# Gated cross-attention followed by a gated feed-forward with low-rank expert terms

A Trainium2 kernel in raw Bass, and a series of changes to it. Each change is traced through the code, then its result is given.

The kernel handles 16 batch rows of 100 tokens: it normalises `x`, projects queries in four chunks of four batches, projects keys and values per batch, and forms softmax attention with the row maxima taken head by head. Many operands are split into high and low float32r parts, so that products are summed from several matmul terms in PSUM. SP and GpSimd queues load and restack data, the tensor engine runs projections, scores and transposes, the scalar engine does exponentials and PSUM copies, and the vector engine does row maxima, low parts and residual additions. A feed-forward stage over four chunks then accumulates in `pY`, is copied to `fo`, transposed into `ps[6]` and `ps[7]`, and added into `xs` before the stores to `out`. Every cross-engine order is an explicit semaphore count, such as `dve_s`, `pe_b2`, `d_fo`, `pe_out` and `f_out`.

## The inputs

The reference program's inputs, by name, type and shape:

~~~text
x: float32 [16, 100, 256]
ctx_1024: float32 [16, 361, 256]
g_xattn: float32 [1]
g_ffn: float32 [1]
L0_xattn_Wq: float32 [256, 256]
L0_xattn_bq: float32 [256]
L0_xattn_Wk: float32 [256, 256]
L0_xattn_bk: float32 [256]
L0_xattn_Wv: float32 [256, 256]
L0_xattn_bv: float32 [256]
L0_xattn_Wh: float32 [256, 256]
L0_xattn_bh: float32 [256]
L0_ffn_norm_w: float32 [256]
L0_ffn_w1: float32 [1024, 256]
L0_ffn_w3: float32 [1024, 256]
L0_ffn_w2: float32 [256, 1024]
L0_ffn_gate_w: float32 [8, 256]
L0_ffn_a1: float32 [8, 16, 256]
L0_ffn_b1: float32 [8, 1024, 16]
L0_ffn_a3: float32 [8, 16, 256]
L0_ffn_b3: float32 [8, 1024, 16]
L0_ffn_a2: float32 [8, 16, 1024]
L0_ffn_b2: float32 [8, 256, 16]
~~~

## The kernel

This version passes the check below. Parts that the changes do not touch are left out, as marked.

~~~python
from contextlib import ExitStack
import concourse.bass as bass
from concourse import mybir
ALU = mybir.AluOpType
ACT = mybir.ActivationFunctionType
F32 = mybir.dt.float32
F32R = mybir.dt.float32r
U32 = mybir.dt.uint32
I32 = mybir.dt.int32
AX = mybir.AxisListType
B, S, D = 16, 100, 256
T, TP = 361, 362
H, DH = 16, 16
KT = D // 128
NQ = 4
T0 = [0, 121, 241]
TW = [121, 120, 120]
NT = len(T0)
UN = NQ * NT
VW = DH + 1
CS = 4 * S
NC = B // 4
E_, R, F = 8, 16, 1024
FT = F // 128
ER = E_ * R
LN_EPS, RMS_EPS = 1e-5, 1e-6
def spread(ap, axis, n):
    return ap.broadcast_to([n if i == axis else w for i, w in enumerate(ap.shape)])
def program(nc, x, ctxT, g_x, g_f, wqT, bq, wkT, bk, wvT, bv, whT, bh,
            norm_w, w1T, w3T, w2T, agT, b1T, b3T, a2T, b2T, out):
    es = ExitStack()
    with es:
        sb = lambda n, s, d=F32: es.enter_context(nc.sbuf_tensor(n, s, d))
        sem = lambda n: es.enter_context(nc.semaphore(n))
        o_dram = nc.dram_tensor("o_dram", [B, H * S, DH], F32, kind="Internal").ap()
        v_dram = nc.dram_tensor("v_dram", [H * S, DH], F32, kind="Internal").ap()
        q_dram = nc.dram_tensor("q_dram", [2, 128, NC, 4 * KT * S], F32, kind="Internal").ap()
# ... lines 38 to 66 left out
        with ExitStack() as early:
            sb0 = lambda n, s, d=F32: early.enter_context(nc.sbuf_tensor(n, s, d))
# ... lines 69 to 74 left out
        with ExitStack() as whole:
            w1, w3, b1s, b3s, a2 = [whole.enter_context(nc.sbuf_tensor(n, sh, F32)) for n, sh in shapes[0:5]]
            whole.enter_context(nc.sbuf_tensor("ag_gap", shapes[5][1], F32))
            ag, w2 = [whole.enter_context(nc.sbuf_tensor(n, sh, F32)) for n, sh in shapes[5:7]]
# ... lines 79 to 83 left out
        sba = lambda n, s, d=F32: mid.enter_context(nc.sbuf_tensor(n, s, d))
# ... lines 85 to 88 left out
        KS, QS = [None] * 3, [None] * 3
# ... lines 90 to 131 left out
        with ExitStack() as half:
            zt = half.enter_context(nc.sbuf_tensor("zt", [ER, 2, CS], F32))
# ... lines 134 to 139 left out
        ps = [es.enter_context(nc.psum_tensor(f"bank{i}", [128, 512], F32)) for i in range(8)]
# ... lines 141 to 149 left out
        LAST = NC * FT - 1
        TERMS = ((0, 0), (1, 0), (0, 1))
# ... lines 152 to 166 left out
        QD = 6 * 16
# ... lines 168 to 178 left out
        def stacked(per, b, buf):
            return per * (b // 3 + 1)
        block = es.enter_context(nc.Block())
        def wait(eng, name, value):
            s = m[name] if isinstance(name, str) else name
            if isinstance(value, int) and value <= 0:
                return
            eng.wait_ge(s, value)
        STEPS = range(-2, B + 2)
# ... lines 188 to 194 left out
        def _(sp):
            def x_load(c):
                sp.dma_start(xs[:, 4 * c:4 * c + 4, :], x[4 * c:4 * c + 4].rearrange("b s d -> s b d")).then_inc(x_in[c], 16)
# ... lines 198 to 212 left out
            def body(i):
                if i == -2:
                    for hl in range(2):
                        sp.wait_ge(m[("q_h", "q_l")[hl]], KT)
                        sp.dma_start(q_dram[hl, :, 0, 0:KT * S], qn[:, 0, hl, 0].rearrange("p j s -> p (j s)").bitcast(F32)).then_inc(q_first, 16)
                    sp.wait_ge(m["act_kh"], KT)
                    k_stack(0, 0)
                    sp.wait_ge(m["zero"], 3)
                    sp.wait_ge(q_first, 32)
                    src = q_dram[0].rearrange("(g o p) c s -> o p g c s", g=4, o=2)
                    for row in (0, 64):
                        for odd in range(2):
                            sp.dma_start(QS[0][row + DH * odd:row + DH * odd + DH, :, odd, :, :].rearrange("p g j s -> p g (j s)").bitcast(F32),
                                         src[odd][:, :, 0, 0:KT * S]).then_inc(qs0, 16)
                    for g in range(1, 4):
                        k_stack(0, g)
                    sp.wait_ge(m["q_l"], 2 * KT)
                    for hl in range(2):
                        sp.dma_start(q_dram[hl, :, 0, KT * S:], qn[:, 0, hl, 1:].rearrange("p b j s -> p (b j s)").bitcast(F32)).then_inc(q_out[0], 16)
                if i == -1:
                    sp.wait_ge(m["q_l"], 3 * KT)
                    for hl in range(2):
                        sp.dma_start(q_dram[hl, :, 1, :], qn[:, 1, hl].rearrange("p b j s -> p (b j s)").bitcast(F32)).then_inc(q_out[1], 16)
                    sp.wait_ge(m["act_kh"], KT * 2)
                    for g in range(2):
                        k_stack(1, g)
                    for g in range(2, 4):
                        k_stack(1, g)
                    sp.dma_start(v_dram.rearrange("(h s) d -> h s d", h=H), spread(bv.rearrange("(h o d) -> h o d", h=H, o=1), 1, S)).then_inc(m["w_in"], 16)
                    sp.dma_start(wh[:], whT).then_inc(m["w_in"], 16)
                if has_k(i) and i >= 0:
                    wait(sp, "pe_st", i * UN)
                    sp.wait_ge(m["pe_s"], i * H + H)
                    sp.wait_ge(m["act_kh"], KT * (i + 3))
                    k_stack(i + 2, 0)
                if has_k(i) and i >= 0:
                    for g in range(1, 4):
                        k_stack(i + 2, g)
                if has_o(i):
                    wait(sp, "dve_on", i)
                    sp.dma_start(o_dram[i - 1].rearrange("(h s) d -> s h d", h=H), on[:]).then_inc(m["xo"], 16)
                if i == 0:
                    sp.wait_ge(m["w_in"], 2 * 16)
                    sp.dma_start(xr[:], v_dram.rearrange("(r c) d -> r (c d)", c=H)).then_inc(m["xi"], 16)
                if has_o(i):
                    wait(sp, "xo", 16 * i)
                    wait(sp, "pe_onT", i)
                    sp.dma_start(xr[:], o_dram[i - 1].rearrange("(r c) d -> r (c d)", c=H)).then_inc(m["xi"], 16)
            second_halves = ((w1[:, :, hi_half], w1T[:, :, hi_half]), (w3[:, :, hi_half], w3T[:, :, hi_half]), (b1s[:, hi_half], b1T[:, hi_half]),
                             (b3s[:, hi_half], b3T[:, hi_half]), (a2[:, hi_f], a2T[:, hi_f]), (w2[:, hi_f], w2T[:, hi_f]))
            for i in STEPS:
                body(i)
                if i == B - 1:
                    for dst, src in second_halves:
                        sp.dma_start(dst, src).then_inc(m["fw2_in"], 16)
            for b in range(0, B, 2):
                sp.wait_ge(m["f_out"], b // 2 + 1)
                sp.dma_start(out[b:b + 2].rearrange("b s d -> s b d"), xs[:, b:b + 2, :]).then_inc(m["done"], 16)
            sp.wait_ge(m["done"], 16 * (B // 2))
        @block.gpsimd
        def _(pool):
            nc.gpsimd.memset(ident[:], 0.0).then_inc(m["ident_ok"], 1)
            pool.wait_ge(m["ident_ok"], 1)
            nc.gpsimd.affine_select(out=ident[:], in_=ident[:], compare_op=ALU.not_equal, fill=1.0, base=0,
                                    pattern=[[-1, 128]], channel_multiplier=1).then_inc(m["ident_ok"], 1)
            nc.gpsimd.iota(erow_i[:], pattern=[[0, 1]], base=0, channel_multiplier=1).then_inc(m["iota_ok"], 1)
            for n in range(3):
                nc.gpsimd.memset(QS[n][:].bitcast(F32), 0.0).then_inc(m["zero"], 1)
            def low_w(w):
                pool.wait_ge(m["wkv_h"], w + 1)
                nc.gpsimd.tensor_tensor(wkv[:, w, 1], wst[:, w], wkv[:, w, 0].bitcast(F32), ALU.subtract).then_inc(m["wkv_l"], 1)
            def ctx_low(b):
                if b == 1:
                    pool.wait_ge(m["ctx_ha"], 1)
                else:
                    pool.wait_ge(m["ctx_h"], b if b else 1)
                nc.gpsimd.tensor_tensor(cth[:, b % 2, 1], craw[:, b % 2], cth[:, b % 2, 0].bitcast(F32), ALU.subtract).then_inc(m["ctx_l"], 1)
            def q_load(b, row, hl):
                src = q_dram[hl].rearrange("(g o p) c s -> o p g c s", g=4, o=2)[:, :, :, b // 4, b % 4 * KT * S:(b % 4 + 1) * KT * S]
                for odd in range(2):
                    pool.dma_start(QS[b % 3][row + DH * odd:row + DH * odd + DH, :, odd, :, :].rearrange("p g j s -> p g (j s)").bitcast(F32),
                                   src[odd]).then_inc(qst[b % 3], 16)
            def ctx_load(b):
                wait(pool, "ctx_l", b - 1)
                pool.dma_start(craw[:, b % 2, :, 0:T], ctxT[b]).then_inc(ctx_sw[b % 2], 16)
            def k_stack_low(b):
                pool.wait_ge(m["dve_kl"], KT * b + KT)
                for g in range(4):
                    pool.dma_start(KS[b % 3][64:96, g, :, :].rearrange("p j t -> p (j t)").bitcast(F32),
                                   kn[32 * g:32 * g + 32, b % 2, 1, :, :].rearrange("p j t -> p (j t)").bitcast(F32)).then_inc(klst[b % 3][g], 16)
            late = ((w1[:, :, lo_half], w1T[:, :, lo_half]), (w3[:, :, lo_half], w3T[:, :, lo_half]), (w2[:, lo_f], w2T[:, lo_f]),
                    (b1s[:, lo_half], b1T[:, lo_half]), (b3s[:, lo_half], b3T[:, lo_half]), (a2[:, lo_f], a2T[:, lo_f]), (ag[:], agT), (b2s[:], b2T))
            def late_load(n):
                if n == 0:
                    pool.wait_ge(q_out[0], 64)
                    pool.wait_ge(q_out[1], 64)
                dst, src = late[n]
                pool.dma_start(dst, src).then_inc(m["fw_in"], 16)
            ctx_low(0)
            low_w(0)
            low_w(1)
            pool.wait_ge(m["zero"], 3)
            pool.wait_ge(q_first, 32)
            src = q_dram[1].rearrange("(g o p) c s -> o p g c s", g=4, o=2)
            for odd in range(2):
                pool.dma_start(QS[0][32 + DH * odd:32 + DH * odd + DH, :, odd, :, :].rearrange("p g j s -> p g (j s)").bitcast(F32),
                               src[odd][:, :, 0, 0:KT * S]).then_inc(qst[0], 16)
            k_stack_low(0)
            ctx_low(1)
            ctx_load(2)
            def body(i):
                if i >= -1 and i + 4 < B:
                    ctx_load(i + 4)
                if i == -1:
                    k_stack_low(1)
                if i >= -1 and has_k(i):
                    wait(pool, "pe_st", i * UN)
                    wait(pool, q_out[((i + 2) // 4) % 2], 32 * ((i + 2) // 8 + 1))
                    q_load(i + 2, 0, 0)
                    q_load(i + 2, 32, 1)
                    q_load(i + 2, 64, 0)
                if 2 <= i <= B - 3:
                    pool.wait_ge(m["xn_ok"], B - 2)
                    pool.wait_ge(m["tbh_ok"], 1)
                    for b in range(i - 2, B if i == B - 3 else i - 1):
                        nc.gpsimd.tensor_tensor(xs[:, b, :], xs[:, b, :], tbh[:], ALU.add).then_inc(m["xb_ok"], 1)
                if i >= 0 and has_k(i):
                    wait(pool, "pe_st", i * UN)
                    wait(pool, "pe_s", i * H + H)
                    k_stack_low(i + 2)
                if i >= -1 and has_c(i):
                    ctx_low(i + 3)
                if 0 <= i - 3 < len(late):
                    late_load(i - 3)
                if i == -1:
                    pool.dma_start(bhs[:], spread(bh.rearrange("(o d) -> o d", o=1), 0, S)).then_inc(m["sm_in"], 16)
                    pool.dma_start(gx[:], spread(g_x.rearrange("(o d) -> o d", o=1), 0, 128)).then_inc(m["sm_in"], 16)
                    pool.dma_start(gf[:], spread(g_f.rearrange("(o d) -> o d", o=1), 0, 128)).then_inc(m["sm_in"], 16)
                    pool.dma_start(nw[:], norm_w).then_inc(m["sm_in"], 16)
# ... lines 352 to 358 left out
            def second_u(n, low):
# ... lines 360 to 364 left out
                nc.gpsimd.tensor_tensor((uth, utl)[low][n % 2][:, 2:4], (uTh, uTl)[low][:].bitcast(F32),
                                        spread(md[:].rearrange("p (o s) -> p o s", o=1), 1, 2), ALU.mult).then_inc(m["p_u1"], 1)
            def slot_low(g, slot):
                pool.wait_ge(m["a_awh"], 2 * g + slot + 1)
# ... lines 369 to 396 left out
        def _(act):
# ... lines 398 to 403 left out
            def high_w(w):
                wait(act, ("wk_in", "wv_in")[w], (32, 16)[w])
                nc.scalar.activation(wkv[:, w, 0], wst[:, w], ACT.Copy).then_inc(m["wkv_h"], 1)
            def ctx_high():
                act.wait_ge(ctx_in[1], 16)
                act.wait_ge(m["craw_ok"], 1)
                nc.scalar.activation(cth[:, 1, 0], craw[:, 1], ACT.Copy).then_inc(m["ctx_ha"], 1)
            def ctx_high_of(b):
                act.wait_ge(ctx_sw[b % 2], 16 * (b // 2))
                act.wait_ge(m["pe_v"], NT * (b - 1))
                nc.scalar.activation(cth[:, b % 2, 0], craw[:, b % 2], ACT.Copy).then_inc(m["ctx_h"], 1)
            def turned(n):
                act.wait_ge(m["xnT_t"], n + 1)
                nc.scalar.activation(xnT[:, :, 2 * n * S:2 * (n + 1) * S].rearrange("p k (b s) -> p b k s", b=2),
                                     (pT[2], pO)[n % 2][:, 0:2 * KT * S].rearrange("p (b k s) -> p b k s", b=2, k=KT),
                                     ACT.Copy).then_inc(m["xnT_ok"], 1)
            def q_high(c, j):
                act.wait_ge(m["q_mm"], c * KT + j + 1)
                wait(act, q_out[c % 2], 32 * (c // 2))
                if c == 2:
                    act.wait_ge(q_first, 32)
                nc.scalar.activation(qn[:, c % 2, 0, :, j, :], pT[j][:, 0:CS].rearrange("p (b s) -> p b s", b=4), ACT.Identity, bias=bqs[:, j:j + 1]).then_inc(m["q_h"], 1)
            def q_store(c):
                act.wait_ge(m["q_l"], c * KT + 2 * KT)
                for hl in range(2):
                    act.dma_start(q_dram[hl, :, c, :], qn[:, c % 2, hl].rearrange("p b j s -> p (b j s)").bitcast(F32)).then_inc(q_out[c % 2], 16)
            def k_high(b, j):
                act.wait_ge(m["pe_k"], KT * b + j + 1)
                if j == 0 and b > 1:
                    for g in range(4):
                        wait(act, kst[(b - 2) % 3][g], stacked(32, b - 2, (b - 2) % 3))
                nc.scalar.activation(kn[:, b % 2, 0, j, :], pP[(1, 0)[j]][:, 0:TP], ACT.Identity,
                                     bias=bks[:, j:j + 1]).then_inc(m["act_kh"], 1)
            def v_out(b, t):
                bank = (pS[0], pS[1], pT[2])[t] if b == 0 else pP[1] if b == 1 and t == 1 else pP[0]
                act.wait_ge(m["pe_v"], NT * b + t + 1)
                nc.scalar.activation(va[0:TW[t], b % 3, t, :, 0:DH],
                                     bank[0:TW[t], 0:D].rearrange("p (h d) -> p h d", h=H),
                                     ACT.Copy).then_inc(m["act_v"], 1)
            def row_out(b, half):
                row_copy(b, half)
                row_send(b, half)
            def row_copy(b, half):
                act.wait_ge(m["pe_cT"], 2 * b + half + 1)
                wait(act, ("cr_a", "cr_b")[half], 16 * b)
                nc.scalar.activation(crow[:, half, :], row_bank(b, half)[0:H // 2, 0:S], ACT.Copy).then_inc(m["act_c"], 1)
            def row_send(b, half):
                act.wait_ge(m["act_c"], 2 * b + half + 1)
                act.dma_start(QS[b % 3][96:97, 2 * half:2 * half + 2, :, :, :].rearrange("o a b c d -> o (a b c d)").bitcast(F32),
                              crow[:, half, :].bitcast(F32)).then_inc(m[("cr_a", "cr_b")[half]], 16)
            def expo(b, u):
                n = b * UN + u
                t = u % NT
                act.wait_ge(m["pe_st"], n + 1)
                wait(act, "pe_pv", n - UN + 1)
                nc.scalar.activation(pt[0:TW[t], u, :], pT[u % 3][0:TW[t], 0:CS], ACT.Exp,
                                     scale=float(DH) ** -0.5).then_inc(m["act_e"], 1)
            def normed(c):
                act.wait_ge(m["xnT_t"], 2 * c - 2)
                act.wait_ge(m["nmr_ok"], 3)
                act.wait_ge(m["xn_ok"], 6)
                for b in range(4 * c, 4 * c + 4):
                    nc.scalar.activation(xn[:, b % 8, :], xs[:, b, :], ACT.Identity, bias=nmr[:, b:b + 1],
                                         scale=rstd[:, b:b + 1]).then_inc(m["xn_ok"], 1)
            def rooted(n, b0, b1):
                act.wait_ge(m["st3"], n + 1)
                nc.scalar.activation(rstd[:, b0:b1], rv[:, b0:b1], ACT.Sqrt).then_inc(m["rstd_ok"], 1)
            rooted(0, 0, 4)
            act.wait_ge(m["nmr_ok"], 1)
            for b in range(2, 4):
                nc.scalar.activation(xn[:, b, :], xs[:, b, :], ACT.Identity, bias=nmr[:, b:b + 1], scale=rstd[:, b:b + 1]).then_inc(m["xn1_ok"], 1)
            turned(0)
            turned(1)
# ... lines 477 to 486 left out
            v_out(0, 1)
            v_out(0, 2)
            turned(2)
            turned(3)
            ctx_high()
            q_high(1, 0)
            q_high(1, 1)
            rooted(2, 8, B)
            k_high(1, 0)
            k_high(1, 1)
            normed(2)
            turned(4)
            turned(5)
            q_high(2, 0)
            row_out(0, 0)
            q_high(2, 1)
            v_out(1, 0)
            normed(3)
            v_out(1, 1)
            turned(6)
            turned(7)
            nc.scalar.activation(warm_e[:], nmr[:, 0:1], ACT.Exp).then_inc(m["exp_ok"], 1)
            q_high(3, 0)
            q_high(3, 1)
            v_out(1, 2)
            def w_high(p):
                whole_w, high, low = pieces[p]
                if p == 0:
                    act.wait_ge(m["fw_in"], 8 * 16)
                    act.wait_ge(m["pe_v"], NT * B)
                    act.wait_ge(m["pe_st"], (B - 2) * UN)
                if p == 7:
                    act.wait_ge(m["fw2_in"], 6 * 16)
                nc.scalar.activation(high, whole_w, ACT.Copy).then_inc(m["a_w"], 1)
            def normed_x(n, k):
                b = 4 * n + k
                act.wait_ge(m["nw"], 13 if n < 2 else 26)
                wait(act, "pe_t1", 2 * n)
                nc.scalar.activation(tx[:, k], xs[:, b, :], ACT.Identity, bias=nms[:, b:b + 1], scale=scl[:, b:b + 1]).then_inc(m["a_tx"], 1)
            def tokens_high(n, j):
                act.wait_ge(m["pe_t1"], 2 * n + j + 1)
                if n == 0:
                    act.wait_ge(m["pe_st"], (B - 2) * UN)
                bank = pX[n][j]
                nc.scalar.activation(tth[n % 2][:, j], bank[:, 0:CS], ACT.Copy, scale=nw[:, j:j + 1]).then_inc(m["a_tth"], 1)
            def halves_of_weight(n):
                act.wait_ge(m["d_dm"], n + 1)
                wait(act, "pe_w", n)
                nc.scalar.activation(th[:], dm[:], ACT.Tanh, scale=0.5).then_inc(m["a_th"], 1)
            def u_high(n, a):
                act.wait_ge(m["pe_u"], 2 * n + a + 1)
                nc.scalar.activation(uTh[:, a], bU[n][a][:, 0:CS], ACT.Copy).then_inc(m["a_uh"], 1)
            def silu(g, slot):
                n = 2 * g + slot
# ... lines 541 to 543 left out
            def slot_high(g, slot):
                act.wait_ge(m["d_aw"], 2 * g + slot + 1)
                wait(act, "pe_z", g - 1)
                nc.scalar.activation(awh[:, g % 2, slot], hb[:, slot], ACT.Copy).then_inc(m["a_awh"], 1)
            def sum_high(g):
                act.wait_ge(m["d_aws"], g + 1)
                wait(act, "pe_fy", g - 1)
                nc.scalar.activation(awsh[:, g % 2], aws[:], ACT.Copy).then_inc(m["a_sh"], 1)
            def out_half(c):
                act.wait_ge(m["pe_b2"], 2 * c + 1)
                nc.scalar.activation(fo[:, 0], pY[0][:, 0:CS], ACT.Copy).then_inc(m["a_fo"], 1)
            def body(i):
                b = i + 2
                row_copy(i, 1)
                row_send(i, 1)
                if has_o(i):
                    wait(act, "pe_pv", i * UN)
                    wait(act, "pe_oT", i - 1)
                    nc.scalar.activation(osb[:].rearrange("p q s -> p (q s)"), pO[:, 0:CS], ACT.Copy).then_inc(m["act_o"], 1)
                expo(i, 0)
                k_high(b, 0)
                expo(i, 1)
                k_high(b, 1)
                expo(i, 2)
                expo(i, 3)
                expo(i, 4)
                expo(i, 5)
                wait(act, "pe_pv", i * UN)
                v_out(b, 0)
                expo(i, 6)
                row_copy(i + 1, 0)
                expo(i, 7)
                v_out(b, 1)
                expo(i, 8)
                expo(i, 9)
                row_send(i + 1, 0)
                expo(i, 10)
                expo(i, 11)
                v_out(b, 2)
                if has_c(i):
                    ctx_high_of(i + 3)
                if i == 0:
                    q_store(2)
                    act.wait_ge(m["sm_in"], 4 * 16)
                    nc.scalar.activation(tgx[:], gx[:], ACT.Tanh).then_inc(m["tg_ok"], 1)
                    nc.scalar.activation(tgf[:], gf[:], ACT.Tanh).then_inc(m["tgf_ok"], 1)
                if i == 1:
                    q_store(3)
# ... lines 592 to 621 left out
            def last_step():
                row_copy(B - 1, 1)
                act.wait_ge(m["pe_pv"], (B - 1) * UN)
                act.wait_ge(m["pe_oT"], B - 2)
                nc.scalar.activation(osb[:].rearrange("p q s -> p (q s)"), pO[:, 0:CS], ACT.Copy).then_inc(m["act_o"], 1)
                row_send(B - 1, 1)
                w_high(6)
# ... lines 629 to 649 left out
            act.wait_ge(m["pe_oT"], B - 1)
            nc.scalar.activation(osb[:].rearrange("p q s -> p (q s)"), pO[:, 0:CS], ACT.Copy).then_inc(m["act_o"], 1)
            for g in range(NC * FT):
                c, f = g // FT, g % FT
# ... lines 654 to 671 left out
                if g < LAST:
                    sum_high(g)
                if more and f == 2:
                    tokens_high(c + 1, 0)
                    tokens_high(c + 1, 1)
                if more and f == 4:
                    u_high(c + 1, 0)
                    u_high(c + 1, 1)
            out_half(NC - 1)
        @block.vector
        def _(dve):
            nc.vector.memset(nmax[:], 0.0).then_inc(m["nm_ok"], 1)
            nc.vector.memset(va[:, :, :, :, DH:VW], 1.0).then_inc(m["va_ok"], 1)
            nc.vector.memset(craw[:, :, :, T:TP], 0.0).then_inc(m["craw_ok"], 1)
            nc.vector.memset(KS[0][96:97].bitcast(F32), 1.0).then_inc(m["ones"], 1)
            def ctx_high(b):
                if b == 0:
                    dve.wait_ge(ctx_in[0], 16)
                else:
                    dve.wait_ge(ctx_sw[b % 2], 16 * (b // 2))
                    dve.wait_ge(m["pe_v"], NT * (b - 1))
                nc.vector.tensor_copy(cth[:, b % 2, 0], craw[:, b % 2]).then_inc(m["ctx_h"], 1)
            def stat(c):
                dve.wait_ge(x_in[c], 16)
                for b in range(4 * c, 4 * c + 4):
                    if b == 2:
                        dve.wait_ge(x_half, 16)
                    nc.vector.bn_stats(stats[:, b, :], xs[:, b, :]).then_inc(m["st0"], 1)
            def spread_of(n, b0, b1):
                dve.wait_ge(m["st0"], b1)
                for b in range(b0, b1):
                    nc.vector.bn_aggr(mv[:, b, :], stats[:, b, :]).then_inc(m["st1"], 1)
                dve.wait_ge(m["st1"], b1)
                nc.vector.tensor_scalar(rv[:, b0:b1], mv[:, b0:b1, 1], LN_EPS, None, ALU.add).then_inc(m["st2"], 1)
                dve.wait_ge(m["st2"], n + 1)
                nc.vector.reciprocal(rv[:, b0:b1], rv[:, b0:b1]).then_inc(m["st3"], 1)
            def shift_of(n, b0, b1):
                dve.wait_ge(m["rstd_ok"], n + 1)
                nc.vector.scalar_tensor_tensor(nmr[:, b0:b1], mv[:, b0:b1, 0], -1.0, rstd[:, b0:b1], ALU.mult, ALU.mult).then_inc(m["nmr_ok"], 1)
                dve.wait_ge(m["nmr_ok"], n + 1)
            def normed(b0, b1):
                for b in range(b0, b1):
                    nc.vector.tensor_scalar(xn[:, b % 8, :], xs[:, b, :], rstd[:, b:b + 1], nmr[:, b:b + 1],
                                            ALU.mult, ALU.add).then_inc(m["xn_ok"], 1)
            def q_low(c, j, r=slice(0, 4)):
                dve.wait_ge(m["q_h"], c * KT + j + 1)
                nc.vector.scalar_tensor_tensor(qn[:, c % 2, 1, r, j, :], pT[j][:, r.start * S:r.stop * S].rearrange("p (b s) -> p b s", b=r.stop - r.start),
                                               bqs[:, j:j + 1], qn[:, c % 2, 0, r, j, :].bitcast(F32),
                                               ALU.add, ALU.subtract).then_inc(m["q_l"], 1)
            def k_low(b, j):
                dve.wait_ge(m["act_kh"], KT * b + j + 1)
                if j == 0 and b > 1:
                    for g in range(4):
                        wait(dve, klst[(b - 2) % 3][g], stacked(16, b - 2, (b - 2) % 3))
                nc.vector.scalar_tensor_tensor(kn[:, b % 2, 1, j, :], pP[(1, 0)[j]][:, 0:TP], bks[:, j:j + 1],
                                               kn[:, b % 2, 0, j, :].bitcast(F32), ALU.add, ALU.subtract).then_inc(m["dve_kl"], 1)
            def variance(b):
                dve.wait_ge(m["dve_x1"], b + 1)
                nc.vector.bn_stats(stats[:, b, :], xs[:, b, :]).then_inc(m["g0"], 1)
                dve.wait_ge(m["g0"], b + 1)
                nc.vector.bn_aggr(mv[:, b, :], stats[:, b, :]).then_inc(m["g1"], 1)
            def root(group, k):
                r = slice(group * (B // 2), (group + 1) * (B // 2))
# ... lines 735 to 836 left out
            def out_half(c):
                dve.wait_ge(m["pe_b2"], 2 * c + 2)
                nc.vector.tensor_copy(fo[:, 1], pY[1][:, 0:CS]).then_inc(m["d_fo"], 1)
            def added(c, pair):
                dve.wait_ge(m["pe_out"], 2 * c + pair + 1)
                xb = xs[:, 4 * c + 2 * pair:4 * c + 2 * pair + 2, :].rearrange("p b d -> p (b d)")
                nc.vector.scalar_tensor_tensor(xb, ps[6 + pair][0:S, 0:2 * D], tgf[0:S, :], xb, ALU.mult, ALU.add).then_inc(m["f_out"], 1)
            def shares(i):
                dve.wait_ge(m["pe_oT"], i)
                o3 = pP[1][0:S, :].rearrange("p (h c) -> p h c", c=32)
                nc.vector.reciprocal(rz[:].rearrange("p (h o) -> p h o", o=1), o3[:, :, DH:VW]).then_inc(m["dve_rz"], 1)
            def quotient(i):
# ... lines 849 to 851 left out
                nc.vector.tensor_tensor(on[:], o3[:, :, 0:DH], spread(rz[:].rearrange("p (h o) -> p h o", o=1), 2, DH),
                                        ALU.mult).then_inc(m["dve_on"], 1)
            def turned_o(i):
                dve.wait_ge(m["pe_onT"], i)
                nc.vector.tensor_copy(ot[:].rearrange("p k s -> p (k s)"), pP[1][:, 0:KT * S]).then_inc(m["dve_ot"], 1)
            def first_sum(i):
                dve.wait_ge(m["pe_y"], i)
                wait(dve, "xb_ok", i - 1)
                nc.vector.scalar_tensor_tensor(xs[:, i - 2, :], pP[1][0:S, 0:D], tgx[0:S, :], xs[:, i - 2, :],
                                               ALU.mult, ALU.add).then_inc(m["dve_x1"], 1)
            def head(b, h):
                n = b * H + h
                dve.wait_ge(m["pe_s"], n + 1)
                if h % 8 == 0:
                    wait(dve, "pe_cT", 2 * b - 1 + h // 8)
                pos = h // 4 * 4 + h % 2 * 2 + h % 4 // 2
                nc.vector.tensor_reduce(nmax[:, h // 8, pos % 8:pos % 8 + 1], pS[h % 2][0:S, 0:T], AX.X, ALU.max, negate=True).then_inc(m["dve_s"], 1)
# ... lines 869 to 885 left out
            normed(4, 6)
            k_low(0, 0)
            k_low(0, 1)
            normed(6, 8)
            q_low(0, 0, slice(1, 4))
            q_low(0, 1, slice(1, 4))
            stat(2)
            stat(3)
            q_low(1, 0)
            q_low(1, 1)
            head(0, 0)
            head(0, 1)
            spread_of(2, 8, B)
            head(0, 2)
            head(0, 3)
            shift_of(2, 8, B)
            k_low(1, 0)
            head(0, 4)
            head(0, 5)
            k_low(1, 1)
            head(0, 6)
            head(0, 7)
            q_low(2, 0)
            head(0, 8)
            q_low(2, 1)
            head(0, 9)
            ctx_high(2)
            head(0, 10)
            head(0, 11)
            head(0, 12)
            q_low(3, 0)
            head(0, 13)
            q_low(3, 1)
            head(0, 14)
            head(0, 15)
            def body(i):
                b = i + 2
                head(i + 1, 0)
                head(i + 1, 1)
                head(i + 1, 2)
                head(i + 1, 3)
                k_low(b, 0)
                head(i + 1, 4)
                head(i + 1, 5)
                k_low(b, 1)
                if has_o(i):
                    shares(i)
                head(i + 1, 6)
                head(i + 1, 7)
                if has_o(i):
                    quotient(i)
                head(i + 1, 8)
                head(i + 1, 9)
                head(i + 1, 10)
                head(i + 1, 11)
                if has_y(i):
                    turned_o(i)
                head(i + 1, 12)
                head(i + 1, 13)
                if i == 11:
                    for k in range(3):
                        root(0, k)
                if i == 12:
                    for k in range(7, 10):
                        root(0, k)
                head(i + 1, 14)
                head(i + 1, 15)
                if i == 1:
                    dve.wait_ge(m["pe_y"], 1)
                    dve.wait_ge(m["tg_ok"], 1)
                    nc.vector.tensor_tensor(bhs[:], pP[1][0:S, 0:D], bhs[:], ALU.add).then_inc(m["bh_ok"], 1)
                    dve.wait_ge(m["bh_ok"], 1)
                    nc.vector.tensor_scalar(tbh[:], bhs[:], tgx[0:S, :], None, ALU.mult).then_inc(m["tbh_ok"], 1)
                elif has_y(i) and i < B - 3:
                    first_sum(i)
                if 3 <= i < B - 3:
                    variance(i - 3)
                if i == 11:
                    for k in range(3, 7):
                        root(0, k)
                if i == 12:
                    for k in range(10, 13):
                        root(0, k)
# ... lines 969 to 1065 left out
                if more and f == 6:
                    first_u(c + 1, 1)
                    weights_of_two(c + 1)
            low_rank_last(0)
            slot_low_last()
            low_rank_last(1)
            dve.wait_ge(m["d_zt"], 2 * NC)
            dve.wait_ge(m["pe_b2"], 2 * (NC - 1))
            nc.vector.tensor_tensor(zm[:], zt[:, 0], zt[:, 1], ALU.add).then_inc(m["d_zm"], 1)
            dve.wait_ge(m["pe_b2"], 2 * NC)
            for pair in range(2):
                cs = slice(pair * 2 * S, (pair + 1) * 2 * S)
                nc.vector.tensor_copy(fo[:, 1, cs], pY[1][:, cs]).then_inc(m["d_fo"], 1)
            added(NC - 1, 0)
            added(NC - 1, 1)
        @block.tensor
        def _(pe):
            mm = nc.tensor.matmul
            pe.wait_ge(m["ident_ok"], 2)
            def turn(n):
                if n == 1:
                    pe.wait_ge(m["xn1_ok"], 2)
                else:
                    pe.wait_ge(m["xn_ok"], 2 * n + 2 if n == 0 else 2 * n)
                if n == 2:
                    pe.wait_ge(m["act_v"], 3)
                wait(pe, "xnT_ok", n - 1)
                for k in range(2):
                    for j in range(KT):
                        last = nc.tensor.transpose((pT[2], pO)[n % 2][:, (k * KT + j) * S:(k * KT + j + 1) * S],
                                                   xn[:, (2 * n + k) % 8, j * 128:(j + 1) * 128], ident[0:S, 0:S])
                last.then_inc(m["xnT_t"], 1)
            def q_proj(c, j):
                if j == 0:
                    pe.wait_ge(m["wq_in"], 32)
                    pe.wait_ge(m["xnT_ok"], 2 * c + 2)
                if c:
                    pe.wait_ge(m["q_l"], c * KT + j + 1)
                for k in range(KT):
                    last = mm(pT[j][:, 0:CS], wq[:, k, j * 128:(j + 1) * 128], xnT[:, k, c * CS:(c + 1) * CS],
                              start=k == 0, stop=k == KT - 1)
                last.then_inc(m["q_mm"], 1)
            def k_proj(b, j):
                if j == 0:
                    pe.wait_ge(m["wkv_l"], 1)
                    pe.wait_ge(m["ctx_l"], b + 1)
                k_part(b, j, 0, 6)
# ... lines 1113 to 1119 left out
            def v_proj(b, t):
                v_part(b, t, 0, 6)
# ... lines 1122 to 1129 left out
            def s_head(b, h):
                n = b * H + h
                g, j = h // 4, h % 4 // 2
                if h == 0:
                    if b == 0:
                        pe.wait_ge(qs0, 64)
                    wait(pe, qst[b % 3], stacked(QD, b, b % 3) - (64 if b % 3 == 0 else 0))
                if h % 4 == 0:
                    wait(pe, kst[b % 3][g], stacked(32, b, b % 3))
                    wait(pe, klst[b % 3][g], stacked(16, b, b % 3))
                if b == 0 and h < 2:
                    pe.wait_ge(m["act_v"], h + 1)
                wait(pe, "dve_s", n - 1)
                mm(pS[h % 2][0:S, 0:TP], QS[b % 3][0:96, g, h % 2, j, :], KS[b % 3][0:96, g, j, :],
                   start=True, stop=True).then_inc(m["pe_s"], 1)
# ... lines 1145 to 1152 left out
                row_turn(b, 1)
            def st_unit(b, u):
                n = b * UN + u
                q, t = u // NT, u % NT
                if u == 0:
                    wait(pe, "cr_a", 16 * (b + 1))
                if u == UN // 2:
                    wait(pe, "cr_b", 16 * (b + 1))
                wait(pe, "act_e", n - 2)
                for j in range(KT):
                    last = mm(pT[u % 3][0:TW[t], j * 2 * S:(j + 1) * 2 * S],
                              KS[b % 3][:, q, j, T0[t]:T0[t] + TW[t]],
                              QS[b % 3][:, q, :, j, :], start=True, stop=True)
                last.then_inc(m["pe_st"], 1)
            def pv_unit(b, u):
                n = b * UN + u
                q, t = u // NT, u % NT
                if u == 0:
                    wait(pe, "act_o", b)
# ... lines 1172 to 1318 left out
            def down(g, half):
                c, f = g // FT, g % FT
                ds = slice(half * 128, (half + 1) * 128)
                if f == 0 and c:
                    pe.wait_ge(m[("a_fo", "d_fo")[half]], c)
                if half == 0:
                    if g == 0:
# ... lines 1326 to 1346 left out
                for half in range(2):
                    ds = slice(half * 128, (half + 1) * 128)
                    for t, (hw, hc) in enumerate(TERMS):
                        mm(pY[half][:, 0:CS], (w2h, w2l)[hw][:, FT - 1, ds], (awh, awl)[hc][:, LAST % 2, slot], start=False, stop=False)
            def out_turn_last():
                pe.wait_ge(m["d_wb"], 2 * NC)
                pe.wait_ge(m["a_fo"], NC)
                for k in range(4):
                    nc.tensor.transpose(ps[6 + k // 2][0:S, k % 2 * D:k % 2 * D + 128], fo[:, 0, k * S:(k + 1) * S], ident[:])
                for k in range(4):
                    if k % 2 == 0:
                        pe.wait_ge(m["d_fo"], NC + k // 2)
                    col = k % 2 * D + 128
                    last = nc.tensor.transpose(ps[6 + k // 2][0:S, col:col + 128], fo[:, 1, k * S:(k + 1) * S], ident[:])
                    if k % 2:
                        last.then_inc(m["pe_out"], 1)
            def down_low(c):
                pe.wait_ge(m["d_zm"], c + 1)
                for half in range(2):
                    mm(pY[half][:, 0:CS], b2s[:, half * 128:(half + 1) * 128], zm[:], start=False, stop=True).then_inc(m["pe_b2"], 1)
            def out_turn(c):
                pe.wait_ge(m["a_fo"], c + 1)
                pe.wait_ge(m["d_fo"], c + 1)
                pe.wait_ge(m["d_wb"], 2 * min(c + 2, NC))
                for k in range(4):
                    for half in range(2):
                        col = k % 2 * D + half * 128
                        last = nc.tensor.transpose(ps[6 + k // 2][0:S, col:col + 128], fo[:, half, k * S:(k + 1) * S], ident[:])
                    if k % 2:
                        last.then_inc(m["pe_out"], 1)
            def keep_warm(n):
                pe.wait_ge(m["q_l"], 3 * KT)
                for _ in range(n):
                    nc.tensor.transpose(pT[0][:, 0:128], ident[:], ident[:])
# ... lines 1381 to 1391 left out
            v_proj(0, 2)
            turn(2)
            turn(3)
            q_proj(1, 0)
            q_proj(1, 1)
            s_head(0, 0)
            s_head(0, 1)
            pe.wait_ge(m["dve_kl"], 1)
            k_proj(1, 0)
            keep_warm(3)
            s_head(0, 2)
            s_head(0, 3)
            pe.wait_ge(m["dve_kl"], 2)
            k_proj(1, 1)
            s_head(0, 4)
            keep_warm(4)
            s_head(0, 5)
            keep_warm(4)
            s_head(0, 6)
            keep_warm(3)
            turn(4)
            turn(5)
            keep_warm(4)
            s_head(0, 7)
            q_proj(2, 0)
            s_head(0, 8)
            pe.wait_ge(m["dve_kl"], 3)
            row_turn(0, 0)
            q_proj(2, 1)
            s_head(0, 9)
            pe.wait_ge(m["dve_kl"], 4)
            v_proj(1, 0)
            s_head(0, 10)
            s_head(0, 11)
            pe.wait_ge(m["act_c"], 1)
            v_proj(1, 1)
            s_head(0, 12)
            turn(6)
            turn(7)
            q_proj(3, 0)
            s_head(0, 13)
            q_proj(3, 1)
            s_head(0, 14)
            pe.wait_ge(m["act_v"], 4)
            v_proj(1, 2)
            s_head(0, 15)
            pe.wait_ge(ones_in, 32)
            pe.wait_ge(m["xnT_ok"], 2 * NC)
            pe.wait_ge(m["q_l"], KT * NC + KT)
            def body(i):
                b = i + 2
                s_head(i + 1, 0)
                if i == 0:
                    second_rows(0)
                st_unit(i, 0)
                s_head(i + 1, 1)
                if i == 2:
                    pe.wait_ge(m["tbh_ok"], 1)
# ... lines 1450 to 1621 left out
INPUTS = ("x ctxT g_x g_f wqT bq wkT bk wvT bv whT bh norm_w w1T w3T w2T agT b1T b3T a2T b2T").split()
def kernel(**inputs):
# ... lines 1624 to 1648 left out
    for n in INPUTS:
        arrays[n] = laid[n]
        args.append(nc.dram_tensor(n, laid[n].shape, mybir.dt.from_np(laid[n].dtype), kind="ExternalInput").ap())
    args.append(nc.dram_tensor("y", (B, S, D), F32, kind="ExternalOutput").ap())
# ... lines 1653 to 1656 left out
~~~

## The check

Each version is built for the chip and then run in the instruction-level simulator with its race detector on. The run must end, and the outputs must be finite and agree with the reference within bounds. A version can fail by a data race (a PSUM bank conflict among them), a semaphore race, a deadlock, NaN or inf, wrong values, a read of memory that it has not written, or a refusal by the build. The simulator fills memory that was never written with NaN and refuses most reads of bytes that still belong to an earlier tile.

## Change 1, to the kernel above

~~~diff
--- before.py
+++ after.py
@@ -1406,13 +1406,14 @@
             s_head(0, 4)
             keep_warm(4)
             s_head(0, 5)
-            keep_warm(4)
+            keep_warm(2)
+            turn(4)
             s_head(0, 6)
+            keep_warm(2)
+            s_head(0, 7)
+            keep_warm(2)
+            turn(5)
             keep_warm(3)
-            turn(4)
-            turn(5)
-            keep_warm(4)
-            s_head(0, 7)
             q_proj(2, 0)
             s_head(0, 8)
             pe.wait_ge(m["dve_kl"], 3)
@@ -1422,12 +1423,12 @@
             pe.wait_ge(m["dve_kl"], 4)
             v_proj(1, 0)
             s_head(0, 10)
-            s_head(0, 11)
+            turn(6)
+            turn(7)
             pe.wait_ge(m["act_c"], 1)
             v_proj(1, 1)
+            s_head(0, 11)
             s_head(0, 12)
-            turn(6)
-            turn(7)
             q_proj(3, 0)
             s_head(0, 13)
             q_proj(3, 1)
@@ -1437,7 +1438,6 @@
             s_head(0, 15)
             pe.wait_ge(ones_in, 32)
             pe.wait_ge(m["xnT_ok"], 2 * NC)
-            pe.wait_ge(m["q_l"], KT * NC + KT)
             def body(i):
                 b = i + 2
                 s_head(i + 1, 0)
~~~

On the tensor engine, turn(4) to turn(7) move among the s_head and keep_warm calls, and the wait on q_l before the main body is dropped. Two things are to be checked: whether q_low(3, 0) and q_low(3, 1) have read pT[0] and pT[1] before st_unit overwrites them, and whether turn(6) and turn(7) wait on nothing that needs the later v_proj(1, 1).

`q_low(3, 0)` and `q_low(3, 1)` read `pT[0]` and `pT[1]`; `st_unit(0, 0)` and `st_unit(0, 1)` overwrite them, and their `act_e` wait is at most 0. `body(0)` issues `s_head(1, 0)` first, where n = 16 and `wait(pe, "dve_s", n - 1)` asks for 15, the count of `head(0, 14)`. Both `q_low` calls precede `head(0, 14)` on the vector queue, which the Trainium skill's PSUM page calls strict FIFO. They themselves wait for `q_h` at 7 and 8, so the scalar reads are over too.

`turn(6)` waits for `xn_ok` at 12 and `xnT_ok` at 5, `turn(7)` for 14 and 6. Six early `xn_ok` counts, four from `normed(2)` and four from `normed(3)` make 14, and `turned(5)` makes 6. On the scalar queue these stand ahead of `v_out(1, 1)`, which needs `v_proj(1, 1)`. The `v_out(1, 0)` before `normed(3)` needs `v_proj(1, 0)`, which precedes `turn(6)`. `turn(4)` and `turn(5)` need `normed(2)`, behind `k_high(1, 1)`, whose `k_proj(1, 1)` is still earlier.

Verdict: it passes the check.

Result: the version passed the check.

## Change 2, to the kernel above

~~~diff
--- before.py
+++ after.py
@@ -1353,9 +1353,8 @@
                 pe.wait_ge(m["a_fo"], NC)
                 for k in range(4):
                     nc.tensor.transpose(ps[6 + k // 2][0:S, k % 2 * D:k % 2 * D + 128], fo[:, 0, k * S:(k + 1) * S], ident[:])
+                pe.wait_ge(m["d_fo"], NC)
                 for k in range(4):
-                    if k % 2 == 0:
-                        pe.wait_ge(m["d_fo"], NC + k // 2)
                     col = k % 2 * D + 128
                     last = nc.tensor.transpose(ps[6 + k // 2][0:S, col:col + 128], fo[:, 1, k * S:(k + 1) * S], ident[:])
                     if k % 2:
~~~

In out_turn_last, the two waits on d_fo, one per pair of transposes, become a single wait for NC before the loop, while the vector engine's two pair copies stay. Two things are to be checked: whether each pe_out increment still follows every transpose into the bank that added reads, and whether d_fo at NC covers every column of fo[:, 1] that the loop reads.

In the second loop k = 0 and 1 write `ps[6]` and k = 2 and 3 write `ps[7]`, and `last.then_inc(m["pe_out"], 1)` fires at k = 1 and k = 3, raising the count to 7 and 8. The four transposes from `fo[:, 0]` are issued earlier on the same engine, whose matmuls complete in program order. So 7 means `ps[6]` is complete and 8 means `ps[7]` is, which are the counts `added(NC - 1, 0)` and `added(NC - 1, 1)` await. This place holds.

On the vector engine, pair 0 copies columns 0:200 of `fo[:, 1]` and takes `d_fo` from 3 to NC = 4; pair 1 copies 200:400 and takes it to 5. The tensor engine's one wait asks for 4, so pair 0's copy alone releases all four transposes.

k = 0 and 1 read columns 0:200, which are covered. k = 2 reads 200:300, written by pair 1's copy, and nothing between the wait and that transpose asks for 5. The read into `ps[7]` is unordered against the write, and columns not yet copied would reach `xs` through `added(NC - 1, 1)`.

Verdict: it fails with a data race.

Result: the version failed with a data race.

~~~text
RaceCondition: Single-core race (core 0)
READ(fo) without proper synchronization with prior op WRITE(fo) which is DVE instruction #754, but this READ is only synchronized with DVE instructions through #753.
Prior Instruction I-4498 : DVE TensorCopy out=[dt.float32@fo_set+600:[[800, 128], [1, 200]]] in=[dt.float32@bank1_set+200:[[512, 128], [1, 200]]]  update:S[s_d_fo]++1
Current Instruction I-9558 :  PE Matmult out=[dt.float32@bank7_set+128:[[512, 100], [1, 128]]] in=[dt.float32@ident_set:[[128, 128], [1, 128]], dt.float32@fo_set+600:[[800, 128], [1, 100]]] start_tensor_calc=True stop_tensor_calc=True is_transpose=True tile_size=(128, 128) tile_position=(0, 0) 
~~~

## Change 3, to the kernel above

~~~diff
--- before.py
+++ after.py
@@ -267,8 +267,9 @@
                         sp.dma_start(dst, src).then_inc(m["fw2_in"], 16)
             for b in range(0, B, 2):
                 sp.wait_ge(m["f_out"], b // 2 + 1)
-                sp.dma_start(out[b:b + 2].rearrange("b s d -> s b d"), xs[:, b:b + 2, :]).then_inc(m["done"], 16)
-            sp.wait_ge(m["done"], 16 * (B // 2))
+                n = 1 if b == B - 2 else 2
+                sp.dma_start(out[b:b + n].rearrange("b s d -> s b d"), xs[:, b:b + n, :]).then_inc(m["done"], 16)
+            sp.wait_ge(m["done"], 16 * (B // 2 + 1))
         @block.gpsimd
         def _(pool):
             nc.gpsimd.memset(ident[:], 0.0).then_inc(m["ident_ok"], 1)
@@ -295,9 +296,9 @@
             def ctx_load(b):
                 wait(pool, "ctx_l", b - 1)
                 pool.dma_start(craw[:, b % 2, :, 0:T], ctxT[b]).then_inc(ctx_sw[b % 2], 16)
-            def k_stack_low(b):
+            def k_stack_low(b, g0=0, g1=4):
                 pool.wait_ge(m["dve_kl"], KT * b + KT)
-                for g in range(4):
+                for g in range(g0, g1):
                     pool.dma_start(KS[b % 3][64:96, g, :, :].rearrange("p j t -> p (j t)").bitcast(F32),
                                    kn[32 * g:32 * g + 32, b % 2, 1, :, :].rearrange("p j t -> p (j t)").bitcast(F32)).then_inc(klst[b % 3][g], 16)
             late = ((w1[:, :, lo_half], w1T[:, :, lo_half]), (w3[:, :, lo_half], w3T[:, :, lo_half]), (w2[:, lo_f], w2T[:, lo_f]),
@@ -311,14 +312,15 @@
             ctx_low(0)
             low_w(0)
             low_w(1)
+            k_stack_low(0, 0, 2)
             pool.wait_ge(m["zero"], 3)
             pool.wait_ge(q_first, 32)
             src = q_dram[1].rearrange("(g o p) c s -> o p g c s", g=4, o=2)
             for odd in range(2):
                 pool.dma_start(QS[0][32 + DH * odd:32 + DH * odd + DH, :, odd, :, :].rearrange("p g j s -> p g (j s)").bitcast(F32),
                                src[odd][:, :, 0, 0:KT * S]).then_inc(qst[0], 16)
-            k_stack_low(0)
             ctx_low(1)
+            k_stack_low(0, 2, 4)
             ctx_load(2)
             def body(i):
                 if i >= -1 and i + 4 < B:
@@ -458,11 +460,11 @@
                 wait(act, "pe_pv", n - UN + 1)
                 nc.scalar.activation(pt[0:TW[t], u, :], pT[u % 3][0:TW[t], 0:CS], ACT.Exp,
                                      scale=float(DH) ** -0.5).then_inc(m["act_e"], 1)
-            def normed(c):
+            def normed(c, k0, k1):
                 act.wait_ge(m["xnT_t"], 2 * c - 2)
                 act.wait_ge(m["nmr_ok"], 3)
                 act.wait_ge(m["xn_ok"], 6)
-                for b in range(4 * c, 4 * c + 4):
+                for b in range(4 * c + k0, 4 * c + k1):
                     nc.scalar.activation(xn[:, b % 8, :], xs[:, b, :], ACT.Identity, bias=nmr[:, b:b + 1],
                                          scale=rstd[:, b:b + 1]).then_inc(m["xn_ok"], 1)
             def rooted(n, b0, b1):
@@ -493,18 +495,19 @@
             q_high(1, 1)
             rooted(2, 8, B)
             k_high(1, 0)
+            normed(2, 0, 4)
             k_high(1, 1)
-            normed(2)
             turned(4)
             turned(5)
+            normed(3, 0, 3)
             q_high(2, 0)
             row_out(0, 0)
             q_high(2, 1)
+            normed(3, 3, 4)
             v_out(1, 0)
-            normed(3)
-            v_out(1, 1)
             turned(6)
             turned(7)
+            v_out(1, 1)
             nc.scalar.activation(warm_e[:], nmr[:, 0:1], ACT.Exp).then_inc(m["exp_ok"], 1)
             q_high(3, 0)
             q_high(3, 1)
@@ -678,6 +681,8 @@
                     u_high(c + 1, 0)
                     u_high(c + 1, 1)
             out_half(NC - 1)
+            act.wait_ge(m["f_out"], 2 * NC + 1)
+            act.dma_start(out[B - 1:B].rearrange("b s d -> s b d"), xs[:, B - 1:B, :]).then_inc(m["done"], 16)
         @block.vector
         def _(dve):
             nc.vector.memset(nmax[:], 0.0).then_inc(m["nm_ok"], 1)
@@ -892,32 +897,32 @@
             stat(2)
             stat(3)
             q_low(1, 0)
+            head(0, 0)
             q_low(1, 1)
-            head(0, 0)
             head(0, 1)
             spread_of(2, 8, B)
             head(0, 2)
+            shift_of(2, 8, B)
             head(0, 3)
-            shift_of(2, 8, B)
             k_low(1, 0)
             head(0, 4)
             head(0, 5)
+            head(0, 6)
             k_low(1, 1)
-            head(0, 6)
             head(0, 7)
             q_low(2, 0)
             head(0, 8)
             q_low(2, 1)
             head(0, 9)
-            ctx_high(2)
             head(0, 10)
             head(0, 11)
             head(0, 12)
+            ctx_high(2)
+            head(0, 13)
             q_low(3, 0)
-            head(0, 13)
-            q_low(3, 1)
             head(0, 14)
             head(0, 15)
+            q_low(3, 1)
             def body(i):
                 b = i + 2
                 head(i + 1, 0)
@@ -1077,7 +1082,10 @@
                 cs = slice(pair * 2 * S, (pair + 1) * 2 * S)
                 nc.vector.tensor_copy(fo[:, 1, cs], pY[1][:, cs]).then_inc(m["d_fo"], 1)
             added(NC - 1, 0)
-            added(NC - 1, 1)
+            dve.wait_ge(m["pe_out"], 2 * NC)
+            for o in range(2):
+                xb = xs[:, B - 2 + o, :]
+                nc.vector.scalar_tensor_tensor(xb, ps[7][0:S, o * D:(o + 1) * D], tgf[0:S, :], xb, ALU.mult, ALU.add).then_inc(m["f_out"], 1)
         @block.tensor
         def _(pe):
             mm = nc.tensor.matmul
@@ -1159,6 +1167,8 @@
                 if u == UN // 2:
                     wait(pe, "cr_b", 16 * (b + 1))
                 wait(pe, "act_e", n - 2)
+                if b == 0 and u < KT:
+                    pe.wait_ge(m["q_l"], KT * NC + KT - 1 + u)
                 for j in range(KT):
                     last = mm(pT[u % 3][0:TW[t], j * 2 * S:(j + 1) * 2 * S],
                               KS[b % 3][:, q, j, T0[t]:T0[t] + TW[t]],
@@ -1398,7 +1408,7 @@
             s_head(0, 1)
             pe.wait_ge(m["dve_kl"], 1)
             k_proj(1, 0)
-            keep_warm(3)
+            keep_warm(2)
             s_head(0, 2)
             s_head(0, 3)
             pe.wait_ge(m["dve_kl"], 2)
~~~

The last output row gets its own addition and a store from the scalar queue, k_stack_low(0) is split, and several startup calls on the scalar and vector engines are reordered. Two things are to be checked: whether the f_out and done counts cover each row of the last pair, and whether turned(6) and turned(7) ahead of v_out(1, 1) leave no circular wait with the tensor engine.

`added` raises `f_out` once per call, so chunks 0 to 2 and `added(NC - 1, 0)` make 7. The new additions wait for `pe_out` at 8, update rows 14 and 15 and raise `f_out` to 8 and 9. SP at b = 14 waits for 8 and stores only row 14; the scalar queue waits for `2 * NC + 1` = 9 and stores row 15. `done` collects eight stores from SP and one from the scalar queue, 9 × 16 = 144, which is `16 * (B // 2 + 1)`.

`turned(6)` and `turned(7)` need `turn(6)` and `turn(7)`, which follow `v_proj(1, 1)` and `s_head(0, 12)` on the tensor engine. The turns ask for `xn_ok` at 12 and 14; the early six, `normed(2, 0, 4)` and `normed(3, 0, 3)` make 13, and `normed(3, 3, 4)` makes 14. `act_c` at 1 comes from `row_out(0, 0)`. `s_head(0, 12)` needs `head(0, 10)`, behind `q_low(2, 1)` and so `q_high(2, 1)`. All these scalar calls precede `turned(6)`. `v_proj(1, 2)` asks `act_v` for 4, supplied by `v_out(1, 0)`, so no circle forms.

Verdict: it passes the check.

Result: the version passed the check.
